# A change to a kernel

A Trainium2 kernel in raw Bass. Each change is traced through the code before it is run; then its result is given, and at the end why.

## The inputs

From the reference program:

~~~python
kernel_name = 'mk_conv_attn_hybrid_d2_conv_nchw512_r4_a742fb'
~~~

The reference program's inputs, by name, type and shape:

~~~text
x: float32 [4, 128, 16, 16]
L0_conv_gn_g: float32 [128]
L0_conv_gn_b: float32 [128]
L0_conv_pin_w: float32 [128, 128]
L0_conv_pin_b: float32 [128]
L0_conv_ln1_g: float32 [128]
L0_conv_ln1_b: float32 [128]
L0_conv_vproj_w: float32 [128, 128]
L0_conv_vproj_b: float32 [128]
L0_conv_mvp_w: float32 [128, 128]
L0_conv_mvp_b: float32 [128]
L0_conv_soff_w: float32 [128, 128]
L0_conv_soff_b: float32 [128]
L0_conv_attw_w: float32 [128, 64]
L0_conv_attw_b: float32 [64]
L0_conv_mop_w: float32 [128, 128]
L0_conv_mop_b: float32 [128]
L0_conv_dout_w: float32 [128, 128]
L0_conv_dout_b: float32 [128]
L0_conv_ln3_g: float32 [128]
L0_conv_ln3_b: float32 [128]
L0_conv_geglu_w: float32 [128, 1024]
L0_conv_geglu_b: float32 [1024]
L0_conv_dense_w: float32 [512, 128]
L0_conv_dense_b: float32 [128]
L0_conv_pout_w: float32 [128, 128]
L0_conv_pout_b: float32 [128]
L1_attn_wq: float32 [128, 128]
L1_attn_wk: float32 [128, 128]
L1_attn_wv: float32 [128, 128]
L1_attn_wproj: float32 [128, 128]
L1_ffn_gate_weight: float32 [16, 128]
L1_ffn_w1: float32 [16, 512, 128]
L1_ffn_w2: float32 [16, 128, 512]
~~~

## The kernel

This version passes the check below. Parts that the changes do not touch are left out, as marked.

~~~python
from contextlib import ExitStack
import concourse.bass as bass
from concourse import mybir
ALU = mybir.AluOpType
ACT = mybir.ActivationFunctionType
AX_X = mybir.AxisListType.X
F32 = mybir.dt.float32
BF16 = mybir.dt.bfloat16
F32R = mybir.dt.float32r
U32 = mybir.dt.uint32
I32 = mybir.dt.int32
P = 128
B, C, HW = 4, 128, 256
T = B * HW
TILES = T // P
HALF = T // 2
NH, DH, NP = 8, 16, 8
HP = NH * NP
GROUPS = 8
# ... lines 20 to 25 stand in the diff
PAIRS = AH // 2
E, TOPK, F = 16, 2, 512
FT = F // P
GE = 4
EPS = 1e-5
ROUND = 1.5 * 2 ** 23
# ... lines 32 to 37 left out
WAT, WTOTAL = columns(pin=C, vprojT=C, mvp=C, mopT=C, dout=C, soff=2 * HP, attw=HP,
                      geglu=2 * GE * P, denseT=GE * P, pout=C, wq=AH * HROWS, wk=AH * HROWS, wv=C, wproj=C, gate=E)
VAT, VTOTAL = columns(gn_g=1, gn_b=1, ln1_g=1, ln1_b=1, vproj_b=1, mop_b=1,
                      ln3_g=1, ln3_b=1, geglu_b=2 * GE, dense_b=1, pout_b=1)
RAT, RTOTAL = columns(mvp_b=C, soff_b=2 * HP, attw_b=HP, pin_b=C, dout_b=C)
def build(nc, x, weights, vectors, rows, w1_t, w2_t, out):
    with ExitStack() as ctx:
        def sb(name, shape, dt=F32):
            return ctx.enter_context(nc.sbuf_tensor(name, shape, dt))
        def sem(name):
            return ctx.enter_context(nc.semaphore(name))
        ps = ctx.enter_context(nc.psum_tensor("ps", [P, 8, 512], F32))
        ones_mean = sb("ones_mean", [P, P])
        ident = sb("ident", [P, P])
# ... lines 52 to 68 left out
        raw_by = sb("raw_by", [P, 2])
        high_by = sb("high_by", [P, 2])
        one_row = sb("one_row", [P, 1])
# ... lines 72 to 80 left out
        def W(name):
            a, b = WAT[name]
            return w_sb[:, a:b]
# ... lines 84 to 101 left out
        z1 = q_c
# ... lines 103 to 134 left out
        pair = sb("pair", [P, TILES, HP])
# ... lines 136 to 138 left out
        shared = sb("shared", [P, 2 * AH * HW])
        n_hat = NK * TILES * HP
        hat_y = shared[:, 0:n_hat].rearrange("q (k t r) -> q k t r", k=NK, t=TILES)
        wk3 = shared[:, n_hat:2 * n_hat].rearrange("q (t r k) -> q t r k", t=TILES, k=NK)
        terms_t = shared[:, 2 * n_hat:2 * n_hat + T].bitcast(BF16).rearrange("k (g t) -> k g t", g=2)
        x1_k = shared[:, 0:T].rearrange("k (t c) -> k t c", c=C)
        gelu_g = shared[:, n_hat:n_hat + 2 * HALF].rearrange("f (n t) -> f n t", n=2)
        n_val = B * NH * NK * DH
        hot_words = 2 * NP * HALF // 2
        hot = arena[:, 0:hot_words].bitcast(BF16).rearrange("r (u p b q) -> r u p b q", u=2, p=NP, b=B)
        val_p = [arena[:, hot_words + i * n_val // 2:hot_words + (i + 1) * n_val // 2].bitcast(BF16).rearrange(
            "r (b h k d) -> r b h k d", b=B, h=NH, k=NK) for i in range(PARTS)]
        at_r = hot_words + PARTS * n_val // 2
        val_r = arena[:, at_r:at_r + n_val].rearrange("r (b h k d) -> r b h k d", b=B, h=NH, k=NK)
        prod = hat_y[:, :, :, :].rearrange("q k t r -> q (k t r)").rearrange(
            "q (s b n d) -> q s b n d", s=2, b=2, d=DH)
        msda = sb("msda", [P, TILES, NH, DH])
# ... lines 156 to 164 stand in the diff
        wqk_l = sb("wqk_l", [P, 2 * AH * HROWS], F32R)
        z1_h, z1_l = (w[:, :, :].rearrange("c a t -> c (a t)") for w in (w1_h, w1_l))
# ... lines 167 to 174 stand in the diff
        lg = sb("lg", [P, TILES, E])
        top = sb("top", [P, TILES, 8])
        top_i = sb("top_i", [P, TILES, 8], U32)
        top_f = sb("top_f", [P, TILES, TOPK])
        oh1 = sb("oh1", [P, TILES, E])
        oh2 = sb("oh2", [P, TILES, E])
# ... lines 181 to 183 left out
        chosen_t = pair[:, :, :].rearrange("e a b -> e (a b)").bitcast(BF16)
        gap = sb("gap", [P, TILES])
# ... lines 186 to 202 left out
        def sems(names):
            return [sem(n) for n in names.split()]
        ld_x = [sem(f"ld_x{b}") for b in range(B)]
        ld_v, ld_r, ld_wa, ld_wb, ld_wc, ld_w2 = sems("ld_v ld_r ld_wa ld_wb ld_wc ld_w2")
        ld_w1 = sems("ld_w1_even ld_w1_odd")
        stored, pool_step, dve_step, consts, sel_ready, dve_consts = sems(
            "stored pool_step dve_step consts sel_ready dve_consts")
        bias_ready, x_biased = sems("bias_ready x_biased")
        gn_moments, gn_grouped, gn_varied, gn_stded, xn_ready = sems(
            "gn_moments gn_grouped gn_varied gn_stded xn_ready")
        pin_mm, t0_ready, fuse_mm, fuse_ready = sems("pin_mm t0_ready fuse_mm fuse_ready")
        lns = {n: {k: sem(f"{n}_{k}") for k in ("var", "std", "rstd", "norm", "turned", "out")}
               for n in ("ln1", "ln3", "lna", "lnf")}
        proj_mm, proj_ready, val_mm, val_p0, val_r1, val_p1 = sems(
            "proj_mm proj_ready val_mm val_p0 val_r1 val_p1")
        y_halved, pair_ready, sq_ready, logit_sub, logit_exp = sems("y_halved pair_ready sq_ready logit_sub logit_exp")
        x_sided, hat_x_ready, rest_ready, y_sided, y_abs, hat_y_ready, hat_y2_ready = sems(
            "x_sided hat_x_ready rest_ready y_sided y_abs hat_y_ready hat_y2_ready")
        terms_ready, terms_mm, terms_t_ready, wk3_ready = sems("terms_ready terms_mm terms_t_ready wk3_ready")
        dist_mm, hot_ready, g_ready, g_free, prod_free = sems("dist_mm hot_ready g_ready g_free prod_free")
        msda_mm, msda_c_ready, out_mm, t1_ready, t1_mm, t1_c_ready = sems(
            "msda_mm msda_c_ready out_mm t1_ready t1_mm t1_c_ready")
        geglu_parted, hn_h_ready, hn_l_ready, wqk_parted, z1_h_ready, z1_l_ready = sems(
            "geglu_parted hn_h_ready hn_l_ready wqk_parted z1_h_ready z1_l_ready")
        gate_mm, lin_mm, gelu_ready, ff_ready, x1_mm, x1_ready = sems(
# ... lines 228 to 234 stand in the diff
        inv_ready, o_ready, ot_mm, o_c_ready, ap_mm, x2_ready, x2_mm, x2_c_ready = sems(
            "inv_ready o_ready ot_mm o_c_ready ap_mm x2_ready x2_mm x2_c_ready")
        lg_mm, gap_ready, e2_ready, route_ready, rt_mm, route_t_ready, cnt_mm, cnt_read = sems(
            "lg_mm gap_ready e2_ready route_ready rt_mm route_t_ready cnt_mm cnt_read")
        z2_parted, w1h_ready, w1_parted, mb_mm, xm_ready, h_mm, h_used = sems(
            "z2_parted w1h_ready w1_parted mb_mm xm_ready h_mm h_used")
        hmean_ready, y_summed, y_rows_ready, y_mm, y_ready, moe_mm, y_out_ready = sems(
            "hmean_ready y_summed y_rows_ready y_mm y_ready moe_mm y_out_ready")
        def half(t, h):
            return t[:, h * HALF:(h + 1) * HALF]
        def four(t, h):
            return t[:, 4 * h:4 * h + 4, :].rearrange("k t c -> k (t c)")
        def rows4(t):
            return t.unsqueeze(1).to_broadcast([P, 4, P])
        def proj_ps(h):
# ... lines 250 to 258 stand in the diff
        U_CREDIT = 5
        CONSTS = 7
        VALUE_ORDER = (2, 3, 0, 1)
        SLOTS = (6, 2, 4, 6, 2, 4, 2, 4)
        BACK = (5, 3, 3, 3, 3, 3, 2, 2)
        block = ctx.enter_context(nc.Block())
        @block.sync
        def _(sp):
            a, b1 = WAT["mvp"][1], WAT["attw"][1]
            for b in range(B):
                sp.dma_start(x_sb[:, b * HW:(b + 1) * HW], x[b]).then_inc(ld_x[b], 16)
            sp.dma_start(v_sb[:, :], vectors).then_inc(ld_v, 16)
            sp.dma_start(w_sb[:, 0:a], weights[:, 0:a]).then_inc(ld_wa, 16)
            sp.dma_start(r_sb[:, :], rows.to_broadcast([P, RTOTAL])).then_inc(ld_r, 16)
# ... lines 273 to 278 left out
            with sp.Fori(0, E // 2 - 1) as i:
                for n in range(2):
                    sp.wait_ge(w1_parted, 2 * i + n + 1)
                    sp.dma_start(w1_sb[:, n, :], w1_t[bass.ds(2 * i + 2 + n, 1)].rearrange("e d f -> (e d) f")).then_inc(
# ... lines 283 to 289 left out
        def _(pool):
            nc.gpsimd.memset(one_c[:, :], 1.0)
            nc.gpsimd.memset(ident[:, :], 0.0).then_inc(pool_step, 1)
# ... lines 293 to 318 left out
            def hat(out, at, k, spare, sided, ready):
                nc.gpsimd.tensor_scalar(out, at, 1.0 - k, 1.0, ALU.add, ALU.min)
                nc.gpsimd.tensor_scalar(spare, at, float(-k), 0.0, ALU.add, ALU.max).then_inc(sided, 1)
# ... lines 322 to 327 left out
            pool.wait_ge(rest_ready, 1)
            hat(hat_y[:, 2, :, :], y_rest[:, :, :], 2, spare, y_sided, hat_y2_ready)
            pool.wait_ge(ld_wc, 16)
            wqk = w_sb[:, WAT["wq"][0]:WAT["wk"][1]]
            for w, high, low, parted in ((W("geglu"), geglu_h, geglu_l, geglu_parted),
                                         (wqk, wqk_h[:, :], wqk_l[:, :], wqk_parted)):
# ... lines 334 to 344 stand in the diff
            nc.gpsimd.memset(chosen_b[:, :, :], 0.0).then_inc(pool_step, 1)
            for h in range(2):
                pool.wait_ge(lns["lnf"]["out"], h + 1)
                nc.gpsimd.tensor_copy(half(z2_h, h).bitcast(F32R), half(z2, h)).then_inc(z2_parted, 1)
            for h in range(2):
                pool.wait_ge(z2_parted, h + 1)
                nc.gpsimd.tensor_tensor(half(z2_l, h), half(z2, h), half(z2_h, h), ALU.subtract).then_inc(z2_parted, 1)
            with pool.Fori(0, E // 2) as i:
                for n in range(2):
                    pool.wait_ge(ld_w1[n], 16 * i + 16)
                    pool.wait_ge(h_mm, 2 * FT * i + FT * n + FT)
                    nc.gpsimd.tensor_tensor(w1_h[:, n, :], w1_sb[:, n, :],
                                            one_c[:, 0:1].to_broadcast([P, F]), ALU.mult).then_inc(w1h_ready, 1)
# ... lines 358 to 361 left out
        def _(act):
            def ln_std_of(s, halves=(0, 1)):
                for h in halves:
                    act.wait_ge(s["var"], h + 1)
                    nc.scalar.activation(ln_std[:, 4 * h:4 * h + 4], ln_mv[:, 4 * h:4 * h + 4, 1], ACT.Sqrt,
                                         bias=eps_c[:, 0:1]).then_inc(s["std"], 1)
            def ln_out(s, bank, dst, gain=1.0, bias=0.0, halves=(0, 1)):
                for h in halves:
                    act.wait_ge(s["turned"], 4 * (h + 1))
                    nc.scalar.activation(half(dst, h), ps[:, bank + h, :], ACT.Identity,
                                         scale=gain, bias=bias).then_inc(s["out"], 1)
# ... lines 373 to 375 left out
            nc.scalar.activation(gn_std[:, :], gn_var[:, :], ACT.Sqrt, bias=eps_c[:, 0:1]).then_inc(gn_stded, 1)
            for h in range(2):
                ln_std_of(lns["ln1"], (h,))
                nc.scalar.activation(four(t0_k, h), ps[:, h, :], ACT.Copy).then_inc(t0_ready, 1)
            act.wait_ge(fuse_mm, 1)
            nc.scalar.activation(fused[:, :, :].rearrange("c n k -> c (n k)"), ps[:, 4, :], ACT.Copy).then_inc(fuse_ready, 1)
            act.wait_ge(fuse_mm, 2)
            nc.scalar.activation(w_dp[:, :, :].rearrange("c n k -> c (n k)"), ps[:, 5, :], ACT.Copy).then_inc(fuse_ready, 1)
            nc.scalar.activation(b_dp[:, :], ps[:, 6, 0:1], ACT.Copy).then_inc(fuse_ready, 1)
# ... lines 385 to 387 left out
            act.wait_ge(xn_ready, B)
            nc.scalar.activation(x_sb[:, :], x_sb[:, :], ACT.Identity, bias=b_dp[:, 0:1]).then_inc(x_biased, 1)
            for h in range(2):
                act.wait_ge(y_halved, h + 1)
                for j in range(2):
                    t = 4 * h + 2 * j
                    nc.scalar.activation(proj[:, t:t + 2, :], proj_ps(h)[:, 2 * j:2 * j + 2, :], ACT.Copy).then_inc(
                        proj_ready, 1)
            act.wait_ge(pair_ready, 1)
            nc.scalar.activation(pair_sq[:, :, :], pair[:, :, :], ACT.Square).then_inc(sq_ready, 1)
            def value_rows(s, b):
                return s[:, b, :, :, :].rearrange("r h k d -> r k h d")
            def first_part(n, b):
                act.wait_ge(val_mm, n + 1)
                nc.scalar.activation(value_rows(val_p[0], b), val_ps(b).rearrange("r (k h d) -> r k h d", k=NK, h=NH),
                                     ACT.Copy).then_inc(val_p0, 1)
            for n, b in enumerate(VALUE_ORDER[:3]):
                first_part(n, b)
            for g in range(2):
                act.wait_ge(terms_mm, TILES * (g + 1))
                nc.scalar.activation(terms_t[:, g, :], ps[:, g, :].bitcast(BF16), ACT.Copy).then_inc(terms_t_ready, 1)
            first_part(3, VALUE_ORDER[3])
            def one_hots(i, u, which=range(NP // 2)):
                act.wait_ge(g_ready, 4 * i + 2 * u + 1)
                for c in which:
                    act.wait_ge(dist_mm, 8 * i + 4 * u + c + 1)
                    nc.scalar.activation(hot[:, u, 2 * c:2 * c + 2, :, :],
                                         ps[:, 2 * (c % 2):2 * (c % 2) + 2, :].rearrange("r p (b q) -> r p b q", b=B),
                                         ACT.Relu, scale=-1.0, bias=one_less_sq[:, 0:1]).then_inc(hot_ready, 1)
            act.wait_ge(val_r1, B)
            nc.scalar.activation(val_p[1], val_r, ACT.Copy).then_inc(val_p1, 1)
            act.wait_ge(rest_ready, 1)
            for k in range(2):
                nc.scalar.activation(hat_y[:, k, :, :], y_rest[:, :, :], ACT.Abs,
                                     bias=shift_c[:, k:k + 1]).then_inc(y_abs, 1)
            one_hots(0, 0, range(0, 1))
            act.wait_ge(logit_sub, 1)
            nc.scalar.activation(aw[:, :, :], aw[:, :, :], ACT.Exp).then_inc(logit_exp, 1)
# ... lines 426 to 430 left out
            def keep(src_bank, dst, normed, ready):
                for h in range(2):
                    act.wait_ge(normed, 4 * (h + 1))
                    nc.scalar.activation(four(dst, h), ps[:, src_bank + h, :], ACT.Copy).then_inc(ready, 1)
            for h in range(2):
                act.wait_ge(msda_mm, 4 * (h + 1))
                nc.scalar.activation(half(msda_c, h), ps[:, h, :], ACT.Copy).then_inc(msda_c_ready, 1)
            ln_std_of(lns["ln3"])
            for h in range(2):
                act.wait_ge(lns["ln3"]["turned"], 4 * (h + 1))
                nc.scalar.activation(half(hn_h, h), ps[:, 4 + h, :], ACT.Identity,
                                     scale=V("ln3_g"), bias=V("ln3_b")).then_inc(hn_h_ready, 1)
                ln_out(lns["ln3"], 4, hn, V("ln3_g"), V("ln3_b"), (h,))
            for n in range(2 * GE):
                h, j = n // GE, n % GE
                act.wait_ge(gate_mm, n + 1)
                if n >= 2:
                    act.wait_ge(ff_ready, n - 1)
                nc.scalar.activation(gelu_g[:, n % 2, :], ps[:, n % 2, :], ACT.Gelu,
                                     bias=V("geglu_b", GE + j)).then_inc(gelu_ready, 1)
                if n == 1:
                    keep(2, t1_k, lns["ln3"]["norm"], t1_ready)
                if n == 3:
# ... lines 454 to 490 stand in the diff
                ln_out(lns["lna"], 4, z1, halves=(h,))
# ... lines 492 to 517 stand in the diff
            ln_std_of(lns["lnf"], (1,))
            ln_out(lns["lnf"], 2, z2, halves=(1,))
            for h in range(2):
                act.wait_ge(x2_mm, 4 * (h + 1))
                nc.scalar.activation(half(x2_c, h), ps[:, 6 + h, :], ACT.Copy).then_inc(x2_c_ready, 1)
            act.wait_ge(gap_ready, 2)
            nc.scalar.activation(e2[:, :], gap[:, :], ACT.Exp).then_inc(e2_ready, 1)
            nc.scalar.activation(table_junk[:, :], eps_c[:, :], ACT.Silu)
            with act.Fori(0, E // 2) as i:
                for n in range(2):
                    for f in range(FT):
                        act.wait_ge(h_mm, 2 * FT * i + FT * n + f + 1 + H_CREDIT)
                        c = SLOTS[FT * n + f]
                        nc.scalar.activation(silu_junk[:, :], ps[:, c:c + 2, :].rearrange("f a t -> f (a t)"), ACT.Silu,
                                             accum_out=h_sum[:, bass.ds(2 * i + n, 1), f:f + 1].rearrange(
# ... lines 533 to 535 left out
        def _(dve):
# ... lines 537 to 555 left out
            def ln_apply(s, src, halves=(0, 1)):
                for h in halves:
                    dve.wait_ge(s["std"], h + 1)
                    nc.vector.reciprocal(ln_rstd[:, 4 * h:4 * h + 4], ln_std[:, 4 * h:4 * h + 4]).then_inc(s["rstd"], 1)
                    dve.wait_ge(s["rstd"], h + 1)
                    dve.wait_ge(s["var"], h + 1)
                    for t in range(4 * h, 4 * h + 4):
                        nc.vector.tensor_scalar(nrm[:, t, :], src[:, t, :], ln_mv[:, t, 0:1], ln_rstd[:, t:t + 1],
                                                ALU.subtract, ALU.mult).then_inc(s["norm"], 1)
# ... lines 565 to 669 left out
            for k in range(NK):
# ... lines 671 to 674 left out
                nc.vector.scalar_tensor_tensor(out=wk3[:, :, :, k], in0=hat_y[:, k, :, :], scalar=0.0, in1=hat_x[:, :, :],
                                               op0=ALU.max, op1=ALU.mult).then_inc(wk3_ready, 1)
            dve.wait_ge(t0_ready, 2)
            nc.vector.tensor_tensor(t0_k[:, :, :], t0_k[:, :, :], b_out.unsqueeze(1).to_broadcast([P, TILES, C]),
                                    ALU.add).then_inc(t0_ready, 1)
            dve.wait_ge(wk3_ready, NK)
            with dve.Fori(0, NH) as i:
                for u in range(2):
                    for c in range(2):
# ... lines 684 to 687 left out
                        nc.vector.tensor_tensor(prod[:, c, :, :, :], g,
                                                w.unsqueeze(3).to_broadcast([P, 2, NP * NK, DH]),
                                                ALU.mult).then_inc(g_free, 1)
                    for c in range(2):
                        dve.wait_ge(g_free, 4 * i + 2 * u + c + 1 + FREE_CREDIT)
                        nc.vector.tensor_reduce(msda[:, 4 * c + u:4 * c + u + 3:2, bass.ds(i, 1), :].rearrange(
                                                    "q b h d -> q b (h d)"),
                                                prod[:, c, :, :, :].rearrange("q b n d -> q b d n"),
                                                AX_X, ALU.add).then_inc(prod_free, 1)
            norm(lns["ln3"], 2, out_mm)
            for n in range(2 * GE):
                h, j = n // GE, n % GE
                if n < 2:
                    dve.wait_ge(lns["ln3"]["out"], n + 1)
# ... lines 702 to 704 left out
                dve.wait_ge(lin_mm, n + 1)
                nc.vector.scalar_tensor_tensor(out=half(ff[:, j, :], h), in0=ps[:, 6 + n % 2, :],
                                               scalar=V("geglu_b", j), in1=gelu_g[:, n % 2, :],
                                               op0=ALU.add, op1=ALU.mult).then_inc(ff_ready, 1)
            dve.wait_ge(x1_mm, 4)
            ln_stats(lns["lna"], summed(2), 0)
            ln_apply(lns["lna"], summed(2), (0,))
            def z1_rest(h):
# ... lines 713 to 789 stand in the diff
            ln_apply(lns["lnf"], x2_k, (0,))
            residual_stats(1)
            ln_apply(lns["lnf"], x2_k, (1,))
            for h in range(2):
                tiles = slice(4 * h, 4 * h + 4)
# ... lines 795 to 800 left out
                nc.vector.tensor_tensor(gap[:, tiles], top[:, tiles, 1], top[:, tiles, 0], ALU.subtract).then_inc(gap_ready, 1)
# ... lines 802 to 805 left out
            ex = expert_f[:, :].unsqueeze(1).to_broadcast([P, TILES, E])
# ... lines 807 to 813 left out
            def masked(e, n):
                dve.wait_ge(h_mm, FT * e + FT)
                for h in range(2):
# ... lines 817 to 819 left out
                    nc.vector.tensor_tensor(half(xm_l[:, n, :], h), half(z2_l, h), mask,
                                            ALU.mult).then_inc(xm_ready, 1)
            def means(e, n):
                dve.wait_ge(h_used, FT * e + FT + U_CREDIT)
                dve.wait_ge(y_mm, e + 1)
                nc.vector.tensor_scalar(h_mean[:, n, :], h_sum[:, bass.ds(e, 1), :].rearrange("p e f -> p (e f)"),
                                        inv_cnt[:, bass.ds(e, 1)], None, ALU.mult).then_inc(hmean_ready, 1)
# ... lines 827 to 829 left out
                nc.vector.tensor_scalar(y_rows[:, n, :], w2_of[0], h_mean[:, n, 0:1], None, ALU.mult).then_inc(y_summed, 1)
                for f in range(1, FT):
                    dve.wait_ge(y_summed, (FT - 1) * e + f)
                    nc.vector.scalar_tensor_tensor(out=y_rows[:, n, :], in0=w2_of[f], scalar=h_mean[:, n, f:f + 1],
                                                   in1=y_rows[:, n, :], op0=ALU.mult, op1=ALU.add).then_inc(
# ... lines 835 to 871 left out
        def _(pe):
            def turn(s, bank, halves=(0, 1)):
                for t in range(4 * halves[0], 4 * halves[-1] + 4):
                    pe.wait_ge(s["norm"], t + 1)
                    nc.tensor.transpose(ps[:, bank + t // 4, P * (t % 4):P * (t % 4) + P], nrm[:, t, :],
                                        ident[:, :]).then_inc(s["turned"], 1)
            def tile_of(bank, t):
                return ps[:, bank + t // 4, P * (t % 4):P * (t % 4) + P]
# ... lines 880 to 922 left out
            def values(b):
# ... lines 924 to 927 left out
                for k in range(NK):
                    rows_k = P if k < 2 else P - 1
                    first = b * HW + k
# ... lines 931 to 993 left out
            for t in range(TILES):
                if t == 0:
                    pe.wait_ge(prod_free, 4 * NH + FREE_CREDIT)
                nc.tensor.transpose(tile_of(0, t), msda[:, t, :, :].rearrange("q h d -> q (h d)"),
                                    ident[:, :]).then_inc(msda_mm, 1)
# ... lines 999 to 1004 left out
            def geglu_step(n):
                h, j = n // GE, n % GE
                pe.wait_ge(hn_h_ready, h + 1)
                for at, bank, done, used in ((GE + j, n % 2, gate_mm, gelu_ready), (j, 6 + n % 2, lin_mm, ff_ready)):
# ... lines 1009 to 1014 left out
                    nc.tensor.matmul(ps[:, bank, :], geglu_h[:, cols], half(hn_l, h), start=False, stop=True).then_inc(done, 1)
            def feed_forward_out(t):
# ... lines 1017 to 1020 left out
                pe.wait_ge(ff_ready, GE * (t // 4 + 1))
                for j in range(GE):
                    ins = nc.tensor.matmul(tile_of(2, t), ff[:, j, cols], w_dp[:, j, :], start=False, stop=(j == GE - 1))
                ins.then_inc(x1_mm, 1)
            for n in range(GE):
                geglu_step(n)
            pe.wait_ge(t1_ready, 2)
            for t in range(TILES):
                nc.tensor.transpose(tile_of(4, t), t1_k[:, t, :], ident[:, :]).then_inc(t1_mm, 1)
            geglu_step(GE)
            pe.wait_ge(x_biased, 1)
            for t in range(4):
                feed_forward_out(t)
            for n in range(GE + 1, 2 * GE):
                geglu_step(n)
            for t in range(4, TILES):
# ... lines 1037 to 1155 stand in the diff
                turn(lns["lnf"], 2, (h,))
                pe.wait_ge(x2_ready, h + 1)
                for t in range(4 * h, 4 * h + 4):
                    nc.tensor.transpose(tile_of(6, t), x2_k[:, t, :], ident[:, :]).then_inc(x2_mm, 1)
                pe.wait_ge(lns["lnf"]["out"], h + 1)
                for t in range(4 * h, 4 * h + 4):
                    nc.tensor.matmul(ps[:, 4 + h, t % 4 * E:(t % 4 + 1) * E], z2[:, t * P:(t + 1) * P], W("gate")).then_inc(lg_mm, 1)
# ... lines 1163 to 1167 left out
            def choose(e, h):
                first = isinstance(e, int) and e == 0
                if isinstance(e, int) and e == 1 and h == 0:
# ... lines 1171 to 1175 left out
            def hidden(e, n, following):
# ... lines 1177 to 1179 left out
                for f in range(FT):
# ... lines 1181 to 1193 left out
                    if not following and f == 2:
                        pe.wait_ge(route_ready, 2)
                        for t in range(TILES):
                            nc.tensor.transpose(ps[0:E, 6 + t // 4, P * (t % 4):P * (t % 4) + P], route[:, t, :],
                                                ident[:, :]).then_inc(rt_mm, 1)
# ... lines 1199 to 1231 left out
def kernel(**inputs):
# ... lines 1233 to 1238 left out
    def thrice(w):
        heads = w.T.reshape(C, AH, AD)
# ... lines 1241 to 1243 left out
    parts = dict(pin=L("pin_w"), vprojT=L("vproj_w").T, mvp=L("mvp_w"), soff=soff_w, attw=L("attw_w"),
                 mopT=L("mop_w").T, dout=L("dout_w"), geglu=L("geglu_w"),
                 denseT=L("dense_w").T, pout=L("pout_w"), wq=thrice(a["L1_attn_wq"]), wk=thrice(a["L1_attn_wk"]),
                 wv=a["L1_attn_wv"].T, wproj=a["L1_attn_wproj"].T, gate=a["L1_ffn_gate_weight"].T)
    vecs = {n: L(n).reshape(-1, P).T for n in VAT}
    rows = dict(mvp_b=L("mvp_b"), soff_b=soff_b, attw_b=L("attw_b"), pin_b=L("pin_b"), dout_b=L("dout_b"))
    arrays = dict(
# ... lines 1251 to 1253 left out
        rows=np.concatenate([rows[n] for n in RAT]).reshape(1, RTOTAL),
# ... lines 1255 to 1267 left out
~~~

## The check

Each version is built for the chip and then run in the instruction-level simulator with its race detector on. The run must end, and the outputs must be finite and agree with the reference within bounds. A version can fail by a data race, a semaphore race, a deadlock, NaN or inf, wrong values, a read of memory that it has not written, or a refusal by the build. The simulator fills memory that was never written with NaN and refuses most reads of bytes that still belong to an earlier tile.

## Change 1, to the kernel above

~~~diff
--- before.py
+++ after.py
@@ -20,6 +20,8 @@
 NK = 3
 PARTS = 3
 AH, AD = 8, 16
+UH = 4
+UNITS = B * AH // UH
 HROWS = 64
 SPLIT = 3 * AD
 VCOLS = 32
@@ -156,9 +158,7 @@
         xm_h = sb("xm_h", [P, 2, T], F32R)
         xm_l = sb("xm_l", [P, 2, T], F32R)
         queries = xm_h[:, :, :].rearrange("c s (n t) -> c s n t", n=PAIRS)
-        keys_even = sb("keys_even", [P, AH, HW], F32R)
-        keys_odd = xm_l[:, :, :].rearrange("c s t -> c (s t)").rearrange("c (h t) -> c h t", h=AH)
-        keys = (keys_even[:, :, :], keys_odd)
+        keys = xm_l[:, :, :].rearrange("c s (n t) -> c s n t", n=PAIRS)
         hn_h, hn_l = xm_h[:, 0, :], xm_l[:, 0, :]
         geglu_h, geglu_l = xm_h[:, 1, :], xm_l[:, 1, :]
         wqk_h = sb("wqk_h", [P, 2 * AH * HROWS], F32R)
@@ -167,8 +167,8 @@
         ff_flat = ff[:, :, :].rearrange("k a t -> k (a t)")
         v_cols = ff_flat[:, 0:TILES * AH * VCOLS].rearrange("k (t h c) -> k t h c", t=TILES, h=AH)
         nmax = t0_k[:, :, :].rearrange("q t c -> q (t c)").rearrange("q (t n c) -> q t n c", t=2, n=PAIRS)
-        prob_t = [shared[:, 4 * 2 * HW:].rearrange("k (i c) -> k i c", i=4),
-                  ff_flat[:, TILES * AH * VCOLS:].rearrange("k (i c) -> k i c", i=4)]
+        prob_t = [shared[:, UH * 2 * HW:].rearrange("k (i c) -> k i c", i=UH),
+                  ff_flat[:, TILES * AH * VCOLS:].rearrange("k (i c) -> k i c", i=UH)]
         o_raw = proj[:, :, :].rearrange("q t n -> q (t n)")[:, 0:2 * HW]
         inv_sum = sb("inv_sum", [P, 2, AH])
         o_tok = msda
@@ -228,7 +228,7 @@
             "gate_mm lin_mm gelu_ready ff_ready x1_mm x1_ready")
         qk_mm, high_ready, qk_ready, v_mm, v_ready, v_zeroed = sems(
             "qk_mm high_ready qk_ready v_mm v_ready v_zeroed")
-        keys_zeroed, nmax_zeroed = sems("keys_zeroed nmax_zeroed")
+        nmax_zeroed = sem("nmax_zeroed")
         sc_mm, nmax_ready, nt_mm, nmax_t_ready, st_mm, prob_ready, pv_mm = sems(
             "sc_mm nmax_ready nt_mm nmax_t_ready st_mm prob_ready pv_mm")
         o_raw_ready, turn_mm = sems("o_raw_ready turn_mm")
@@ -250,9 +250,15 @@
             return ps[:, 4 * h:4 * h + 2, :].rearrange("k a (t n) -> k (a t) n", t=2)[:, :, 0:3 * HP]
         def val_ps(b):
             return ps[:, (6, 7, 2, 3)[b], 0:NK * C]
-        def keys_of(slot, n, odd):
-            first = 4 * (n // 2) + odd
-            return keys[slot][HROWS * odd:HROWS * odd + HROWS, first:first + 3:2, :]
+        def of_unit(t, u):
+            b, g = u // 2, u % 2
+            return t[:, b % 2, 2 * g:2 * g + 2, :]
+        def of_head(t, u, i):
+            b, g = u // 2, u % 2
+            rows = slice(HROWS * (i % 2), HROWS * (i % 2) + HROWS)
+            return t[rows, b % 2, 2 * g + i // 2, :]
+        def unit_half(bank, u):
+            return ps[:, bank, (u % 2) * HW:(u % 2 + 1) * HW]
         def psum4(bank):
             return ps[:, bank, :].rearrange("k (t c) -> k t c", t=4)
         HOT_CREDIT, G_CREDIT, FREE_CREDIT, H_CREDIT, Y_CREDIT, O_CREDIT = 2, 3, 2, 2 * FT, 2, 1
@@ -334,11 +340,8 @@
                 nc.gpsimd.tensor_tensor(high, w, one_c[:, 0:1].to_broadcast([P, 2 * GE * P]), ALU.mult).then_inc(parted, 1)
                 pool.wait_ge(parted, 1)
                 nc.gpsimd.tensor_tensor(low, w, high.bitcast(F32), ALU.subtract).then_inc(parted, 1)
-            nc.gpsimd.memset(keys[0].bitcast(F32), 0.0)
             pool.wait_ge(out_mm, TILES)
             nc.gpsimd.memset(t0_k[:, :, :], 0.0).then_inc(nmax_zeroed, 1)
-            pool.wait_ge(lin_mm, 2 * GE)
-            nc.gpsimd.memset(keys[1].bitcast(F32), 0.0).then_inc(keys_zeroed, 1)
             pool.wait_ge(x1_mm, TILES)
             nc.gpsimd.memset(v_cols[:, :, :, AD + 1:], 0.0)
             nc.gpsimd.memset(v_cols[:, :, :, AD:AD + 1], 1.0).then_inc(v_zeroed, 1)
@@ -454,37 +457,54 @@
                     for g in range(2):
                         act.wait_ge(t1_mm, 4 * (g + 1))
                         nc.scalar.activation(half(t1_c, g), ps[:, 4 + g, :], ACT.Copy).then_inc(t1_c_ready, 1)
-            def high_parts(b, slot, n):
-                act.wait_ge(qk_mm, 4 * b + n + 1)
-                if n % 2 == 0:
-                    nc.scalar.activation(queries[:, slot, n:n + 2, :],
-                                         ps[:, 6, :].rearrange("c (n t) -> c n t", n=2), ACT.Identity,
-                                         scale=high_by[:, 0:1]).then_inc(high_ready, 1)
-                    return
-                for odd in range(2):
-                    rows = slice(HROWS * odd, HROWS * odd + HROWS)
-                    ins = nc.scalar.activation(keys_of(slot, n, odd),
-                                               ps[rows, 7, :].rearrange("c (n t) -> c n t", n=2), ACT.Identity,
-                                               scale=high_by[rows, 1:2], bias=one_row[rows, 0:1])
+            def high_parts(u, of_keys):
+                act.wait_ge(qk_mm, 2 * u + of_keys + 1)
+                raw = ps[:, 6 + of_keys, :].rearrange("c (n t) -> c n t", n=2)
+                if of_keys:
+                    ins = nc.scalar.activation(of_unit(keys, u), raw, ACT.Identity, scale=high_by[:, 1:2],
+                                               bias=one_row[:, 0:1])
+                else:
+                    ins = nc.scalar.activation(of_unit(queries, u), raw, ACT.Identity, scale=high_by[:, 0:1])
                 ins.then_inc(high_ready, 1)
-            def exp_scores(b, h):
-                act.wait_ge(st_mm, AH * b + h + 1)
-                if h % 4 == 0:
-                    act.wait_ge(pv_mm, 2 * b + h // 4 + 1)
-                nc.scalar.activation(prob_t[h // 4][:, h % 4, :], ps[:, 2 + h % 2, :], ACT.Exp).then_inc(prob_ready, 1)
+            def exp_scores(u, i):
+                act.wait_ge(st_mm, UH * u + i + 1)
+                if u >= 2 and i == 0:
+                    act.wait_ge(pv_mm, u - 1)
+                nc.scalar.activation(prob_t[u % 2][:, i, :], ps[:, 2 + i % 2, :], ACT.Exp).then_inc(prob_ready, 1)
+            def unit_out(u):
+                act.wait_ge(pv_mm, u + 1)
+                if u >= 2:
+                    act.wait_ge(turn_mm, u - 1)
+                nc.scalar.activation(o_raw[:, (u % 2) * HW:(u % 2 + 1) * HW], unit_half(4, u),
+                                     ACT.Copy).then_inc(o_raw_ready, 1)
+            def values_out(h):
+                act.wait_ge(v_mm, 4 * (h + 1))
+                if h == 0:
+                    act.wait_ge(v_zeroed, 1)
+                nc.scalar.activation(v_cols[:, 4 * h:4 * h + 4, :, 0:AD],
+                                     ps[:, 4, :].rearrange("k (t h d) -> k t h d", t=4, h=AH),
+                                     ACT.Copy).then_inc(v_ready, 1)
             def outputs_out(h):
                 act.wait_ge(ot_mm, 4 * (h + 1))
                 nc.scalar.activation(half(o_c, h), ps[:, 6 + h, :], ACT.Copy).then_inc(o_c_ready, 1)
-            def attend(b, slot, last):
-                for h in range(AH):
-                    exp_scores(b, h)
-                    if last and h == 5:
-                        outputs_out(0)
-                    if h in (0, 1) and not last:
-                        for n in (2 * h, 2 * h + 1):
-                            high_parts(b + 1, 1 - slot, n)
-                act.wait_ge(pv_mm, 2 * b + 2 + FREE_CREDIT)
-                nc.scalar.activation(o_raw, ps[:, 4, :], ACT.Copy).then_inc(o_raw_ready, 1)
+            def unit_step(k):
+                if k + 1 < UNITS:
+                    high_parts(k + 1, 0)
+                if k >= 1 and k - 1 < UNITS:
+                    exp_scores(k - 1, 0)
+                    exp_scores(k - 1, 1)
+                if k + 1 < UNITS:
+                    high_parts(k + 1, 1)
+                if k == 0:
+                    z1_out(1)
+                    values_out(1)
+                if k >= 2:
+                    unit_out(k - 2)
+                if k >= 1 and k - 1 < UNITS:
+                    exp_scores(k - 1, 2)
+                    exp_scores(k - 1, 3)
+                if k == UNITS - 1:
+                    outputs_out(0)
             def z1_out(h):
                 act.wait_ge(lns["lna"]["turned"], 4 * (h + 1))
                 nc.scalar.activation(half(z1_h, h), ps[:, 4 + h, :], ACT.Identity).then_inc(z1_h_ready, 1)
@@ -492,26 +512,13 @@
             ln_std_of(lns["lna"], (0,))
             z1_out(0)
             act.wait_ge(dve_consts, 2)
-            act.wait_ge(keys_zeroed, 1)
-            high_parts(0, 0, 0)
-            high_parts(0, 0, 1)
+            high_parts(0, 0)
+            high_parts(0, 1)
             ln_std_of(lns["lna"], (1,))
-            high_parts(0, 0, 2)
-            high_parts(0, 0, 3)
-            z1_out(1)
-            for h in range(2):
-                act.wait_ge(v_mm, 4 * (h + 1))
-                if h == 0:
-                    act.wait_ge(v_zeroed, 1)
-                nc.scalar.activation(v_cols[:, 4 * h:4 * h + 4, :, 0:AD],
-                                     ps[:, 4 + h, :].rearrange("k (t h d) -> k t h d", t=4, h=AH),
-                                     ACT.Copy).then_inc(v_ready, 1)
+            values_out(0)
             keep(2, x1_k, lns["lna"]["norm"], x1_ready)
-            with act.Fori(0, B // 2 - 1) as i:
-                attend(2 * i, 0, False)
-                attend(2 * i + 1, 1, False)
-            attend(B - 2, 0, False)
-            attend(B - 1, 1, True)
+            for k in range(UNITS + 2):
+                unit_step(k)
             ln_std_of(lns["lnf"], (0,))
             outputs_out(1)
             ln_out(lns["lnf"], 2, z2, halves=(0,))
@@ -713,77 +720,66 @@
                 dve.wait_ge(lns["lna"]["out"], h + 1)
                 nc.vector.tensor_tensor(half(z1_l, h), half(z1, h), half(z1_h, h).bitcast(F32),
                                         ALU.subtract).then_inc(z1_l_ready, 1)
-            nc.vector.memset(gap[:, 4:5], 0.0).then_inc(prob_ready, FREE_CREDIT)
-            nc.vector.memset(gap[:, 5:6], 0.0).then_inc(pv_mm, FREE_CREDIT)
-            nc.vector.memset(gap[:, 6:7], 0.0).then_inc(o_raw_ready, O_CREDIT)
-            nc.vector.memset(gap[:, 7:8], 0.0).then_inc(o_ready, O_CREDIT)
-            def parts(b, slot, n):
-                dve.wait_ge(high_ready, 4 * b + n + 1)
-                if n % 2 == 0:
-                    to = queries[:, slot, n:n + 2, :]
-                    nc.vector.scalar_tensor_tensor(out=to, in0=ps[:, 6, :].rearrange("c (n t) -> c n t", n=2),
-                                                   scalar=raw_by[:, 0:1], in1=to.bitcast(F32),
-                                                   op0=ALU.mult, op1=ALU.add).then_inc(qk_ready, 1)
-                    return
-                for odd in range(2):
-                    rows = slice(HROWS * odd, HROWS * odd + HROWS)
-                    to = keys_of(slot, n, odd)
-                    ins = nc.vector.scalar_tensor_tensor(out=to, in0=ps[rows, 7, :].rearrange("c (n t) -> c n t", n=2),
-                                                         scalar=raw_by[rows, 1:2], in1=to.bitcast(F32),
-                                                         op0=ALU.mult, op1=ALU.add)
-                ins.then_inc(qk_ready, 1)
-            def row_max(b, h):
-                dve.wait_ge(sc_mm, AH * b + h + 1)
-                nc.vector.tensor_reduce(nmax[:, :, h // 2, HROWS * (h % 2) + SPLIT],
-                                        ps[:, h % 2, :].rearrange("q (t k) -> q t k", t=2),
+            def parts(u, of_keys):
+                dve.wait_ge(high_ready, 2 * u + of_keys + 1)
+                to = of_unit(keys if of_keys else queries, u)
+                nc.vector.scalar_tensor_tensor(out=to, in0=ps[:, 6 + of_keys, :].rearrange("c (n t) -> c n t", n=2),
+                                               scalar=raw_by[:, of_keys:of_keys + 1], in1=to.bitcast(F32),
+                                               op0=ALU.mult, op1=ALU.add).then_inc(qk_ready, 1)
+            def row_max(u, i):
+                dve.wait_ge(sc_mm, UH * u + i + 1)
+                nc.vector.tensor_reduce(nmax[:, :, 2 * (u % 2) + i // 2, HROWS * (i % 2) + SPLIT],
+                                        ps[:, i % 2, :].rearrange("q (t k) -> q t k", t=2),
                                         AX_X, ALU.max, negate=True).then_inc(nmax_ready, 1)
-            def max_rows(b, slot):
-                dve.wait_ge(nt_mm, b + 1)
-                to = xm_h[:, slot, :]
-                nc.vector.tensor_tensor(to, to.bitcast(F32), ps[:, 0:2, :].rearrange("c a t -> c (a t)"),
+            def max_rows(u):
+                dve.wait_ge(nt_mm, u + 1)
+                to = of_unit(queries, u)
+                nc.vector.tensor_tensor(to, to.bitcast(F32), ps[:, 5, :].rearrange("c (n t) -> c n t", n=2),
                                         ALU.add).then_inc(nmax_t_ready, 1)
+            def unit_norm(u):
+                b, g = u // 2, u % 2
+                heads = slice(UH * g, UH * g + UH)
+                o_ps = unit_half(4, u).rearrange("q (t h c) -> q t h c", t=2, h=UH)
+                dve.wait_ge(turn_mm, u + 1)
+                nc.vector.reciprocal(inv_sum[:, :, heads], o_ps[:, :, :, AD]).then_inc(inv_ready, 1)
+                dve.wait_ge(inv_ready, u + 1)
+                nc.vector.tensor_tensor(o_tok[:, 2 * b:2 * b + 2, heads, :], o_ps[:, :, :, 0:AD],
+                                        inv_sum[:, :, heads].unsqueeze(3).to_broadcast([P, 2, UH, AD]),
+                                        ALU.mult).then_inc(o_ready, 1)
             def residual_stats(h):
                 dve.wait_ge(ap_mm, 4 * (h + 1))
                 nc.vector.tensor_tensor(four(x2_k, h), four(x1_k, h), ps[:, h, :], ALU.add).then_inc(x2_ready, 1)
                 dve.wait_ge(x2_ready, h + 1)
                 ln_stats(lns["lnf"], x2_k, h)
-            def attend(b, slot, last):
-                if not last:
-                    for n in range(4):
-                        parts(b + 1, 1 - slot, n)
-                    for h in range(AH):
-                        row_max(b + 1, h)
-                    max_rows(b + 1, 1 - slot)
-                else:
+            def unit_step(k):
+                if k < UNITS:
+                    row_max(k, 0)
+                    row_max(k, 1)
+                if k + 1 < UNITS:
+                    parts(k + 1, 0)
+                if k < UNITS:
+                    row_max(k, 2)
+                    row_max(k, 3)
+                if k + 1 < UNITS:
+                    parts(k + 1, 1)
+                if k == 0:
+                    z1_rest(1)
+                if k == UNITS:
                     residual_stats(0)
-                dve.wait_ge(turn_mm, b + 1)
-                o_ps = ps[:, 5, :].rearrange("q (t h c) -> q t h c", t=2, h=AH)
-                nc.vector.reciprocal(inv_sum[:, :, :], o_ps[:, :, :, AD]).then_inc(inv_ready, 1)
-                dve.wait_ge(inv_ready, b + 1)
-                nc.vector.tensor_tensor(o_tok[:, bass.ds(2 * b, 2), :, :], o_ps[:, :, :, 0:AD],
-                                        inv_sum[:, :, :].unsqueeze(3).to_broadcast([P, 2, AH, AD]),
-                                        ALU.mult).then_inc(o_ready, 1)
+                if k >= 2:
+                    unit_norm(k - 2)
+                if k < UNITS:
+                    max_rows(k)
             z1_rest(0)
             dve.wait_ge(x1_mm, 8)
             ln_stats(lns["lna"], summed(2), 1)
             dve.wait_ge(dve_consts, 2)
-            parts(0, 0, 0)
-            parts(0, 0, 1)
+            parts(0, 0)
+            parts(0, 1)
             ln_apply(lns["lna"], summed(2), (1,))
             dve.wait_ge(nmax_zeroed, 1)
-            row_max(0, 0)
-            row_max(0, 1)
-            parts(0, 0, 2)
-            parts(0, 0, 3)
-            for h in range(2, AH):
-                row_max(0, h)
-            max_rows(0, 0)
-            z1_rest(1)
-            with dve.Fori(0, B // 2 - 1) as i:
-                attend(2 * i, 0, False)
-                attend(2 * i + 1, 1, False)
-            attend(B - 2, 0, False)
-            attend(B - 1, 1, True)
+            for k in range(UNITS + 2):
+                unit_step(k)
             nc.vector.memset(lmax[:, 0:1], 0.0).then_inc(h_mm, H_CREDIT)
             nc.vector.memset(lmax[:, 1:2], 0.0).then_inc(h_used, U_CREDIT)
             nc.vector.memset(lmax[:, 2:3], 0.0).then_inc(y_mm, Y_CREDIT)
@@ -1037,119 +1033,119 @@
                 feed_forward_out(t)
                 if t == 5:
                     turn(lns["lna"], 4, (0,))
-            def project(b, n):
-                if not (isinstance(b, int) and b == 0 and n < 2):
-                    pe.wait_ge(qk_ready, 4 * b + n - 1)
+            def project(u, of_keys):
+                b, g = u // 2, u % 2
+                if u:
+                    pe.wait_ge(qk_ready, 2 * u - 1 + of_keys)
                 pe.wait_ge(z1_l_ready, b // 2 + 1)
                 for j in range(2):
-                    at_w = AH * HROWS * (n % 2) + (2 * (n // 2) + j) * P
-                    for k, (w, z) in enumerate(((wqk_h, z1_h), (wqk_l, z1_h), (wqk_h, z1_l))):
-                        ins = nc.tensor.matmul(ps[:, 6 + n % 2, j * HW:(j + 1) * HW], w[:, at_w:at_w + P],
-                                               z[:, bass.ds(b * HW, HW)], start=(k == 0), stop=(k == 2))
+                    at_w = AH * HROWS * of_keys + (2 * g + j) * P
+                    for n, (w, z) in enumerate(((wqk_h, z1_h), (wqk_l, z1_h), (wqk_h, z1_l))):
+                        ins = nc.tensor.matmul(ps[:, 6 + of_keys, j * HW:(j + 1) * HW], w[:, at_w:at_w + P],
+                                               z[:, b * HW:(b + 1) * HW], start=(n == 0), stop=(n == 2))
                 ins.then_inc(qk_mm, 1)
-            def scores(b, slot, h):
-                if h in (0, AH // 2):
-                    pe.wait_ge(qk_ready, 4 * b + (4 if h else 2))
-                if h == 0 and not (isinstance(b, int) and b == 0):
-                    pe.wait_ge(nmax_t_ready, b)
-                if h >= 2:
-                    pe.wait_ge(nmax_ready, AH * b + h - 1)
+            def scores(u, pair):
+                pe.wait_ge(qk_ready, 2 * u + 2)
+                if u or pair:
+                    pe.wait_ge(nmax_ready, UH * u + 2 * pair)
                 for t in range(2):
-                    ins = nc.tensor.matmul(ps[:, h % 2, t * HW:(t + 1) * HW], queries[:, slot, h // 2, t * P:(t + 1) * P],
-                                           keys[slot][:, h, :])
-                ins.then_inc(sc_mm, 1)
-            def turn_max(b):
-                pe.wait_ge(nmax_ready, AH * b + AH)
-                for n in range(PAIRS):
+                    for i in (2 * pair, 2 * pair + 1):
+                        ins = nc.tensor.matmul(ps[:, i % 2, t * HW:(t + 1) * HW], of_head(queries, u, i)[:, t * P:(t + 1) * P],
+                                               of_head(keys, u, i))
+                        if t == 1:
+                            ins.then_inc(sc_mm, 1)
+            def turn_max(u):
+                pe.wait_ge(nmax_ready, UH * u + UH)
+                for n in range(2):
                     for t in range(2):
-                        at_t = (n % 2) * HW + t * P
-                        ins = nc.tensor.transpose(ps[:, n // 2, at_t:at_t + P], nmax[:, t, n, :], ident[:, :])
+                        ins = nc.tensor.transpose(ps[:, 5, n * HW + t * P:n * HW + t * P + P], nmax[:, t, 2 * (u % 2) + n, :],
+                                                  ident[:, :])
                 ins.then_inc(nt_mm, 1)
-            def scores_t(b, slot, h):
-                if h == 0:
-                    pe.wait_ge(nmax_t_ready, b + 1)
-                pe.wait_ge(prob_ready, AH * b + h + 1)
+            def scores_t(u, pair):
+                pe.wait_ge(nmax_t_ready, u + 1)
+                if u or pair:
+                    pe.wait_ge(prob_ready, UH * u + 2 * pair)
                 for t in range(2):
-                    o = ps[:, 2 + h % 2, t * HW:(t + 1) * HW]
-                    ins = nc.tensor.matmul(o, keys[slot][:, h, t * P:(t + 1) * P], queries[:, slot, h // 2, :])
-                ins.then_inc(st_mm, 1)
-            def weigh_values(b, g):
-                pe.wait_ge(prob_ready, AH * b + 4 * g + 4 + FREE_CREDIT)
-                if g == 0:
-                    pe.wait_ge(o_raw_ready, b + O_CREDIT)
+                    for i in (2 * pair, 2 * pair + 1):
+                        ins = nc.tensor.matmul(ps[:, 2 + i % 2, t * HW:(t + 1) * HW], of_head(keys, u, i)[:, t * P:(t + 1) * P],
+                                               of_head(queries, u, i))
+                        if t == 1:
+                            ins.then_inc(st_mm, 1)
+            def weigh_values(u):
+                b, g = u // 2, u % 2
+                pe.wait_ge(v_ready, b // 2 + 1)
+                pe.wait_ge(prob_ready, UH * u + UH)
+                if u >= 2:
+                    pe.wait_ge(o_ready, u - 1)
                 for t in range(2):
-                    for i in range(4):
+                    for i in range(UH):
                         ins = nc.tensor.matmul(ps[VCOLS * i:VCOLS * i + VCOLS, 4, g * HW:(g + 1) * HW],
-                                               v_cols[:, bass.ds(2 * b + t, 1), 4 * g + i, :].rearrange("k t c -> k (t c)"),
+                                               v_cols[:, 2 * b + t, UH * g + i, :],
                                                prob_t[g][:, i, t * HW:(t + 1) * HW], start=(t == 0), stop=(t == 1))
                 ins.then_inc(pv_mm, 1)
-            def turn_out(b):
-                pe.wait_ge(o_raw_ready, b + 1 + O_CREDIT)
-                pe.wait_ge(o_ready, b + O_CREDIT)
+            def turn_out(u):
+                pe.wait_ge(o_raw_ready, u + 1)
                 for t in range(2):
-                    for g in range(2):
-                        at_t = (2 * t + g) * P
-                        ins = nc.tensor.transpose(ps[:, 5, at_t:at_t + P],
-                                                  o_raw[:, g * HW + t * P:g * HW + (t + 1) * P], ident[:, :])
+                    at_t = (u % 2) * HW + t * P
+                    ins = nc.tensor.transpose(ps[:, 4, at_t:at_t + P], o_raw[:, at_t:at_t + P], ident[:, :])
                 ins.then_inc(turn_mm, 1)
+            def values_of(h):
+                pe.wait_ge(lns["lna"]["out"], h + 1)
+                if h:
+                    pe.wait_ge(v_ready, 1)
+                for t in range(4 * h, 4 * h + 4):
+                    nc.tensor.matmul(ps[:, 4, P * (t % 4):P * (t % 4) + P], z1[:, t * P:(t + 1) * P],
+                                     W("wv")).then_inc(v_mm, 1)
             def turn_outputs(h):
-                pe.wait_ge(o_ready, 2 * h + 2 + O_CREDIT)
+                pe.wait_ge(o_ready, 4 * h + 4)
+                if h == 0:
+                    pe.wait_ge(qk_ready, 2 * UNITS)
                 for t in range(4 * h, 4 * h + 4):
                     nc.tensor.transpose(tile_of(6, t), o_tok[:, t, :, :].rearrange("q h d -> q (h d)"),
                                         ident[:, :]).then_inc(ot_mm, 1)
             def project_out(h):
                 pe.wait_ge(o_c_ready, h + 1)
+                if h == 0:
+                    pe.wait_ge(nmax_ready, UH * UNITS)
                 for t in range(4 * h, 4 * h + 4):
                     nc.tensor.matmul(tile_of(0, t), o_c[:, t * P:(t + 1) * P], W("wproj")).then_inc(ap_mm, 1)
-            def attend(b, slot, last):
-                for h in range(AH):
-                    if not last:
-                        if h < 2:
-                            project(b + 1, 2 * h)
-                            project(b + 1, 2 * h + 1)
-                        elif h < 6:
-                            scores(b + 1, 1 - slot, 2 * h - 4)
-                            scores(b + 1, 1 - slot, 2 * h - 3)
-                        elif h == 6:
-                            turn_max(b + 1)
-                    if h + 2 < AH:
-                        scores_t(b, slot, h + 2)
-                    elif not last:
-                        scores_t(b + 1, 1 - slot, h + 2 - AH)
-                    if h % 4 == 3:
-                        weigh_values(b, h // 4)
-                    if last and h == 3:
-                        turn_outputs(0)
-                    if last and h == 5:
-                        project_out(0)
-                turn_out(b)
+            def unit_step(k):
+                if k < UNITS:
+                    scores(k, 0)
+                if k + 1 < UNITS:
+                    project(k + 1, 0)
+                if k >= 1 and k - 1 < UNITS:
+                    scores_t(k - 1, 0)
+                if k == 0:
+                    turn(lns["lna"], 4, (1,))
+                if k + 1 < UNITS:
+                    project(k + 1, 1)
+                if k < UNITS:
+                    scores(k, 1)
+                if k == 0:
+                    values_of(1)
+                if k >= 2:
+                    weigh_values(k - 2)
+                if k >= 1 and k - 1 < UNITS:
+                    scores_t(k - 1, 1)
+                if k == UNITS - 1:
+                    turn_outputs(0)
+                if k >= 2:
+                    turn_out(k - 2)
+                if k == UNITS:
+                    project_out(0)
+                if k < UNITS:
+                    if k == 0:
+                        pe.wait_ge(x1_ready, 2)
+                    turn_max(k)
             pe.wait_ge(z1_h_ready, 1)
             pe.wait_ge(wqk_parted, 2)
             pe.wait_ge(dve_consts, 2)
             project(0, 0)
             project(0, 1)
-            scores(0, 0, 0)
-            scores(0, 0, 1)
-            project(0, 2)
-            project(0, 3)
-            turn(lns["lna"], 4, (1,))
-            scores(0, 0, 2)
-            scores(0, 0, 3)
-            pe.wait_ge(lns["lna"]["out"], 2)
-            for t in range(TILES):
-                nc.tensor.matmul(tile_of(4, t), z1[:, t * P:(t + 1) * P], W("wv")).then_inc(v_mm, 1)
-            for h in range(4, AH):
-                scores(0, 0, h)
-            turn_max(0)
-            pe.wait_ge(v_ready, 2)
-            pe.wait_ge(x1_ready, 2)
-            scores_t(0, 0, 0)
-            scores_t(0, 0, 1)
-            with pe.Fori(0, B // 2 - 1) as i:
-                attend(2 * i, 0, False)
-                attend(2 * i + 1, 1, False)
-            attend(B - 2, 0, False)
-            attend(B - 1, 1, True)
+            values_of(0)
+            for k in range(UNITS + 2):
+                unit_step(k)
             turn_outputs(1)
             project_out(1)
             for h in range(2):
~~~

### Trace

1. The hunks in order.
- Constants: `UH = 4`, `UNITS = 4*8//4 = 8`.
- `keys_even` goes; `keys` views `xm_l` as [c, 2, 4, 256], like `queries`.
- `prob_t`: 4 becomes `UH`. `keys_zeroed` and both key memsets go.
- New views: `of_unit`, `of_head` (64 partitions, from 0 or 64), `unit_half` (half a bank).
- ScalarE: `high_parts`, `exp_scores`, `unit_out`, `values_out`, `unit_step`; banks 2 to 7.
- VectorE: four credit memsets go; `max_rows` reads bank 5, `unit_norm` bank 4.
- TensorE: K=64 `scores` and `scores_t`; `turn_max` moves to bank 5; `values_of`, `weigh_values` and `turn_out` write bank 4.

2. Shapes and writers. `PAIRS = AH // 2 = 4`, so t = 1024/4 = 256. `of_unit` is [128, 2, 256], matching one bank viewed with n=2. `unit_half(4, u)` has 256 columns = 2 × 4 heads × `VCOLS` 32. `high_parts(u, 1)` writes all 128 partitions of `of_unit(keys, u)`, and `scores` reads them behind `qk_ready >= 2u+2`, so no key byte depends on the removed memsets. The removed wait `lin_mm >= 2*GE` protected the GEGLU reads of `xm_l`; `high_parts(0, 1)` waits `qk_mm >= 2`, raised by a later matmul, and the Trainium skill, PSUM — Partial Sum Buffer, states that matmuls complete in program order.

3. Counts without the credits. Increments: `qk_mm`, `high_ready`, `qk_ready` 16 each; `sc_mm`, `nmax_ready`, `st_mm`, `prob_ready` 32 each; `pv_mm`, `turn_mm`, `o_raw_ready`, `o_ready` 8 each. Highest waits at u=7: `qk_ready` 16, `nmax_ready` 32, `prob_ready` 32, `pv_mm` 8, `o_ready` 8 in `turn_outputs(1)`. Each of these semaphores now has one incrementing engine, and every wait is within reach.

4. Row tiles. `scores` alternates rows 0–63 and 64–127, writing bank `i % 2`; `scores_t` writes bank `2 + i % 2`. Even rows always go to banks 0 and 2, odd rows to 1 and 3, so two row tiles never share a bank. Bank 0 or 1 is rewritten only after `nmax_ready >= UH*u + 2*pair`, which counts both earlier `row_max` reads; banks 2 and 3 likewise through `prob_ready`.

5. Can trip 0 deadlock? TensorE `scores(0,0)` needs `qk_ready` 2, from the preamble. `turn(lna, 4, (1,))` writes bank 5 after `ln_apply(..., (1,))`. `values_of(1)` needs `lna out` 2, which ScalarE gives in `z1_out(1)` after `high_parts(1,1)`; that needs `qk_mm` 4 from `project(1,1)`, issued before `values_of(1)`. `turn_max(0)` needs `x1_ready` 2 from `keep`, which precedes ScalarE's loop. `project(4, 0)` needs `z1_l_ready` 2, given at k=0. No cycle appears.

6. Bank 5 at trip 0: `z1_out(1)` reads it and `turn_max(0)` overwrites it. TensorE passes `lna out >= 2` in `values_of(1)` first, and that increment sits on the last of the two reads. In later trips `turn_max(k)` follows `scores_t(k-1, 0)`, which waits `nmax_t_ready >= k`, so `max_rows(k-1)` has finished with the bank.

7. Bank 4 at trip 0. `values_of(0)` waits `lna out` 1 before overwriting what `z1_out(0)` read; `values_of(1)` waits `v_ready` 1. `weigh_values(0)` waits only `v_ready >= 1`, while `values_out(1)` also reads bank 4. It waits too for `prob_ready >= 4`, from `exp_scores(0,3)` in ScalarE's k=1, later in that FIFO queue than `values_out(1)`. That order holds through the queue.

8. Bank 4 in steady state: does a half belong to one user at a time, and is that enough? Take u=0 and u=1.
- TensorE k=2: `weigh_values(0)` writes columns 0:256, `turn_out(0)` waits `o_raw_ready >= 1`, transposes into columns 0:256, and `turn_mm` becomes 1.
- VectorE k=2: `unit_norm(0)` waits `turn_mm >= 1` and reads `unit_half(4, 0)` twice, then raises `o_ready` to 1.
- TensorE k=3: `weigh_values(1)` writes `ps[..., 4, 256:512]`. Its waits are `v_ready >= 1` and `prob_ready >= 8`; `if u >= 2: pe.wait_ge(o_ready, u - 1)` is skipped, and for u=2 it names unit 0 only, the same half.
The Trainium skill, PSUM — Partial Sum Buffer, warns that two engines on one bank and quadrant collide even at disjoint columns, so `unit_norm(0)` must be ordered before `weigh_values(1)` by some other line.

9. The waits TensorE passes between `turn_out(0)` and `weigh_values(1)`. VectorE's k=2 runs `row_max(2, 0..3)`, `parts(3, 0..1)`, `unit_norm(0)`, `max_rows(2)`. In k=3 TensorE issues `scores_t(2, 0)` before `weigh_values(1)`, and it has `pe.wait_ge(nmax_t_ready, u + 1)` = 3, raised by `max_rows(2)`, which follows `unit_norm(0)` in VectorE's FIFO queue. `scores(3,1)` adds `nmax_ready >= 14`, from VectorE's k=3. The suspicion of step 8 closes for u=1, and in the same way for `weigh_values(k-2)` up to k=8, where `scores_t(7, 0)` waits `nmax_t_ready >= 8`, after `unit_norm(5)` of VectorE's k=7.

10. The last trip, k=9. TensorE's `unit_step(9)` has no `scores`, `project` or `scores_t`; it begins with `weigh_values(7)`, writing columns 256:512 of bank 4 on all four quadrants. Its waits: `v_ready >= 2`, `prob_ready >= 32`, `o_ready >= 6` (`unit_norm(5)`). VectorE's k=8 runs `residual_stats(0)` and then `unit_norm(6)`, reading columns 0:256 of bank 4.
- TensorE k=8 ends `turn_out(6)` (`turn_mm` = 7), `project_out(0)` (`ap_mm` = 4), with no `turn_max`.
- `residual_stats(0)` waits `ap_mm >= 4`, so `unit_norm(6)` starts after `project_out(0)`.
- `weigh_values(7)` is the next TensorE work after `project_out(0)`. `prob_ready` 32 comes from ScalarE's `exp_scores(7,3)`, which waits on `st_mm` 32 only, and `o_ready` 6 was given at k=7.
No line ties `weigh_values(7)` to `o_ready >= 7`. Further, `unit_out(7)` on ScalarE reads columns 256:512 after `pv_mm >= 8` and `turn_mm >= 6`, and `turn_out(7)` writes them after `o_raw_ready >= 8`. None of the three waits on anything that `unit_norm(6)` raises. The TensorE writes and the ScalarE read of bank 4 are unordered against the VectorE read of that bank, on the same quadrants.

11. Remaining places. `unit_out(u)` against `unit_norm(u-1)` in the middle trips is ordered through `pv_mm`, by step 9. `unit_norm(u)` waits `turn_mm`, which follows `o_raw_ready`. `inv_sum` halves alternate, and a rewrite comes two trips later, after `unit_norm(u+1)` has waited `inv_ready >= u+2`, raised by a Reciprocal that follows the last read. `queries` of unit 4 overwrite unit 0 at ScalarE k=3, behind `qk_mm` 9, after `scores_t(0,1)`. `prob_t[u % 2]` is guarded by `pv_mm >= u-1`. `turn_outputs(0)` waits `qk_ready` 16 for banks 6 and 7; `project_out(0)` waits `nmax_ready` 32 for bank 0. The zero-region clear by `turn_out` falls between accumulation groups, since both t of `weigh_values` finish first; within `weigh_values` each i has its own quadrant. The layout behind K=64 heads (`thrice`, `raw_by`) lies in lines left out.

12. Weighing. Counts, trip 0 and the middle trips close, the latter through queue order behind `nmax_t_ready`. The drain trip loses that wait: `weigh_values(7)`, `unit_out(7)` and `turn_out(7)` share bank 4 with `unit_norm(6)` and nothing orders them on any schedule. The bytes are disjoint, so a detector working by address alone would let the run end with right values; the check counts a bank conflict as a race. The forecast is a data race on bank 4 at k=9.

Verdict before the run: it fails with a data race (chance of passing: 30 in 100).

### Result

The version failed with a data race.

~~~text
PsumBankConflict: PSUM bank conflict (core 0): DVE READ(ps) and the earlier PE WRITE(ps) both use PSUM bank 4, partitions 0-31, and nothing orders them: the earlier instruction is PE instruction #2241 and engine DVE is only synchronized with PE instructions through #2231.
Prior Instruction I-3031 :  PE Matmult out=[dt.float32@ps_set+2432:[[4096, 128], [1, 128]]] in=[dt.float32@ident_set:[[128, 128], [1, 128]], dt.float32@proj_set+384:[[1536, 128], [1, 128]]] start_tensor_calc=True stop_tensor_calc=True is_transpose=True tile_size=(128, 128) tile_position=(0, 0)  update:S[turn_mm]++1
Current Instruction I-1148 : DVE Reciprocal wait:S[turn_mm]>=7 out=[dt.float32@inv_sum_set:[[16, 128], [8, 2], [1, 4]]] in=[dt.float32@ps_set+2064:[[4096, 128], [32, 8]]]  update:S[inv_ready]++1
~~~

## Trying a fix

Step 10 found it: the Reciprocal waiting `turn_mm` >= 7 is `unit_norm(6)`; the transpose writing offset 2432, bank 4 column 384, is in `turn_out(7)`. #2231 to #2241 spans its two transposes and eight value matmuls. `weigh_values(u)` must await `o_ready` u, which also orders `unit_out(u)`.

~~~diff
--- before.py
+++ after.py
@@ -1076,6 +1076,6 @@
                 pe.wait_ge(v_ready, b // 2 + 1)
                 pe.wait_ge(prob_ready, UH * u + UH)
-                if u >= 2:
-                    pe.wait_ge(o_ready, u - 1)
+                if u:
+                    pe.wait_ge(o_ready, u)
                 for t in range(2):
                     for i in range(UH):
~~~

`weigh_values(7)` now follows `unit_norm(6)`, and `turn_out(7)` and `unit_out(7)` follow it through the queue and `pv_mm`. No cycle arises: `unit_norm(6)` needs `turn_mm` 7 and, before it, `ap_mm` 4, both raised in TensorE's k=8. Middle trips already had this order through `nmax_t_ready`. The count peaks at 7 of 8. The remaining risk is a fault after the drain or wrong values from lines left out. Chance of passing: 86 in 100.

The patched version passed the check.

The run confirms the added order in the simulator; the patched version was not run on a chip. The patch cures the fault: TensorE waits for `unit_norm(u - 1)` before it writes bank 4. It gives up the overlap of `weigh_values(7)` with `residual_stats(0)` and `unit_norm(6)`, and no part of the change. The cause's "#2231 to #2241" is off by one: the ten instructions are #2232 to #2241, since VectorE is already ordered through #2231.

## Why change 1 failed

The message judges by bank and partitions. The Trainium skill, PSUM — Partial Sum Buffer, gives the same rule: two engines on one bank and quadrant collide even at disjoint columns, raising an error and corrupting reads, so a run on a chip would be in error if they overlap (not run). Before the change, `turn_out` wrote bank 5 behind `pe.wait_ge(o_ready, b + O_CREDIT)`, and VectorE did not read bank 4 in the attention loop.

The trace in hindsight. Step 10 decided it, and the message names one of the three accesses it lists. Steps 8 and 9 hold: the `o_ready` wait guarded the same half alone, and `nmax_t_ready` gave the order by bank up to k=8. Step 12's doubt about "a detector working by address alone" is settled: for two engines in PSUM, as here, the detector works by bank and partitions. The other two accesses are the same fault, and one wait in `weigh_values` orders all three. Step 11 rested on left-out lines for the K=64 layout; the patched version does not touch that layout, and it agrees with the reference in the simulator.

To carry over. When a software-pipelined loop splits one PSUM bank into column halves that two engines use on the same quadrants, find the wait that orders them by bank and quadrant on every trip. Check the drain trips separately, where the guarded calls that carried that wait are no longer issued.
